# A change to a kernel

A Trainium2 kernel in raw Bass. Each change is traced through the code before it is run; then its result is given, and at the end why.

## The inputs

The reference program's inputs, by name, type and shape:

~~~text
L0_attn_x: float32 [8, 1024, 256]
L0_attn_Wq: float32 [256, 256]
L0_attn_bq: float32 [256]
L0_attn_Wk: float32 [256, 256]
L0_attn_bk: float32 [256]
L0_attn_Wv: float32 [256, 256]
L0_attn_bv: float32 [256]
L0_attn_Wo: float32 [256, 256]
L0_attn_bo: float32 [256]
L0_attn_g1: float32 [256]
L0_attn_b1: float32 [256]
L0_attn_W1: float32 [256, 1024]
L0_attn_c1: float32 [1024]
L0_attn_W2: float32 [1024, 256]
L0_attn_c2: float32 [256]
L0_attn_g2: float32 [256]
L0_attn_b2: float32 [256]
L0_ffn_gate_w: float32 [8, 256]
L0_ffn_expert_w: float32 [8, 256, 256]
~~~

## The kernel

This version passes the check below. Parts that the changes do not touch are left out, as marked.

~~~python
from contextlib import ExitStack
import concourse.bass as bass
from concourse import mybir
from concourse.alu_op_type import AluOpType as ALU
ACT = mybir.ActivationFunctionType
F32 = mybir.dt.float32
F16 = mybir.dt.float16
BF16 = mybir.dt.bfloat16
AX = mybir.AxisListType
P = 128
W = 64
HD = 16
WS = 16.0
# ... lines 14 to 16 left out
LEAD = 18
MAX_AT = {10: 2, 16: 3}
# ... lines 19 to 21 left out
    def __init__(self, sem, per, credit=0):
        self.sem, self.per, self.credit = sem, per, credit
    def at(self, b, k):
        return b * self.per + (k + self.credit)
def build(nc, x, Wq, bq_c, Wk, bk_c, Wv, bv, Wo, bo, g1_c, b1, W1, c1_c, W2, c2, g2, b2, gateT, expT, b1_c, g1_row, out):
    NB, S, D = x.shape
    F = W1.shape[1]
    E = gateT.shape[1]
    H = D // HD
    T = S // P
    DC = D // P
    FC = F // P
    HALF = S // 2
    TH = T // 2
    G = H // 4
    STEPS = G * T
# ... lines 38 to 43 left out
    WIN = 3 * W
# ... lines 45 to 47 left out
    RUN = 3
# ... lines 49 to 62 left out
    def tiles_at(t):
        return range(max(0, 2 * t - (2 * T - NT)), 2 * t + 2 - (2 * T - NT))
    with ExitStack() as ctx:
        def sb(name, shape, dt):
            return ctx.enter_context(nc.sbuf_tensor(name, shape, dt))
        def count(name, per, credit=0):
            return Count(ctx.enter_context(nc.semaphore(name)), per, credit)
# ... lines 70 to 76 left out
        w1_h, w1_l = sb("w1_h", [P, DC, F], F16), sb("w1_l", [P, DC, F], F16)
        w2_h, w2_l = sb("w2_h", [P, FC, D], F16), sb("w2_l", [P, FC, D], F16)
# ... lines 79 to 81 left out
        c1c = sb("c1c", [P, FC], F32)
        bc = sb("bc", [P, 6, D], F32)
        iota8 = sb("iota8", [P, E], F32)
        before = sb("before", [P, P], F16)
# ... lines 86 to 88 left out
        neghalf = sb("neghalf", [P, T], F32)
# ... lines 90 to 92 left out
        res_r = sb("res_r", [P, T, D], F32)
# ... lines 94 to 103 left out
        sc = sb("sc", [P, T, E], F32)
        oh = sb("oh", [P, T, E], F32)
        oh2 = sb("oh2", [P, max(T, E), E], F32)
        cnt = oh2[:, 0:E, :]
        oh16 = sb("oh16", [P, T + 1, E], F16)
        tiles = sb("tiles", [P, 3, E], F32)
        own = sb("own", [P, NT, E - 1], F32)
# ... lines 111 to 114 left out
        rec = sb("rec", [P, T, H], F32)
        st = sb("st", [P, 3, T, 6], F32)
        mv = sb("mv", [P, 3, T, 2], F32)
# ... lines 118 to 123 stand in the diff
        oT = pool0[:, :, :, :].rearrange("p a c t -> p (a c t)").bitcast(F32).rearrange("p (g t) -> p g t", g=G)
        prob = pool2[:, :].rearrange("p (s h q) -> p s h q", s=3, h=4)
        n1 = pool2[:, 0:T * D].rearrange("p (t d) -> p t d", t=T)
        g32 = pool2[:, T * D:T * D + 2 * HALF].rearrange("p (s t) -> p s t", s=2)
        stage = pool2[:, :]
        rows = pool2[:, (T + 2) * D:(T + 3) * D]
        xs_h, xs_l = (pool2[:, (T + 2 + i) * D:(T + 3 + i) * D].bitcast(F16).rearrange("p (s c q) -> p s c q", s=2, c=DC) for i in range(2))
        xs = xn[:, 0:2 * RUN, :]
        ys = xn[:, 2 * RUN:T, :]
        attn = g32[:, 0, :].rearrange("p (s d) -> p s d", s=2)
        aT = g32[:, 1, :].rearrange("p (s c q) -> p s c q", s=2, c=DC)
# ... lines 135 to 140 stand in the diff
        prep = count("prep", 0)
        pprep = count("pprep", 0)
        prep_mm = count("prep_mm", 0)
        x_in = count("x_in", 16)
        bn0, ag0, ve0, rs0, nm0 = (count(n, k) for n, k in (("bn0", T), ("ag0", T), ("ve0", 1), ("rs0", 1), ("nm0", 1)))
# ... lines 146 to 152 stand in the diff
        scat = count("scat", 16 * T)
        xs_in = [count(f"xs_in{i}", 16 * ((NT // RUN + 1 - i) // 2)) for i in range(2)]
        y_st = [count(f"y_st{i}", 16 * ((NT + 1 - i) // 2)) for i in range(2)]
# ... lines 156 to 163 left out
        S_ps, mx = count("S_ps", 2 * STEPS), count("mx", 2 * STEPS)
# ... lines 165 to 167 left out
        ST_ps, ex_done, masked, pv = (count(n, k) for n, k in (("ST_ps", 2 * STEPS), ("exp_done", 2 * STEPS), ("masked", 2 * STEPS - len(SHARED)), ("pv", STEPS)))
# ... lines 169 to 171 left out
        r1, bn1, ag1, ve1, rs1, nm1, n1_rdy = (count(n, k) for n, k in (("r1", T), ("bn1", T), ("ag1", T), ("ve1", 2), ("rs1", 2), ("nm1", 2), ("n1_rdy", T)))
        nT_ps, nT_h, nT_l = count("nT_ps", 4), count("nT_h", 4), count("nT_l", 4)
        u_ps, gel, g_hi, g_lo = (count(n, 2 * FC) for n in ("u_ps", "gel", "g_hi", "g_lo"))
        h_rdy = count("h_rdy", 2 * T)
        f_ps, bn2, ag2, ve2, rs2, f1 = (count(n, T) for n in ("f_ps", "bn2", "ag2", "ve2", "rs2", "f1"))
        r2 = count("r2", T, credit=1)
        f2 = count("f2", T, credit=TH + 1)
        passed = ctx.enter_context(nc.semaphore("passed"))
# ... lines 180 to 189 left out
        def _(sp):
            def c_in(src, p=P):
                return src.rearrange("(c p) d -> p c d", p=p)
            def load_weights_a():
# ... lines 194 to 197 left out
                ):
                    sp.dma_start(dst, src).then_inc(wa_in.sem, 16)
            def load_weights_b():
# ... lines 201 to 208 left out
                ):
                    sp.dma_start(dst, src).then_inc(wb_in.sem, 16)
            def load_x(b, first=False):
                if not first:
                    sp.wait_ge(res_st.sem, res_st.at(b, 0))
                    sp.sem_inc(passed, 1)
# ... lines 215 to 223 left out
            def stack_loads(b, i, first=False):
                c, qk = divmod(i, 2)
                if not first and qk == 0:
                    sp.wait_ge(ST_ps.sem, ST_ps.at(b - 1, 4 * T * (c + 1)))
                    sp.sem_inc(passed, 1)
                sp.wait_ge(pair_st[i % 2].sem, pair_st[i % 2].at(b, 48 * (i // 2 + 1)))
                for a in range(2):
                    dst = k_s[:, 4 * c:4 * c + 4, :] if qk else q_s[:, 8 * c + a:8 * c + 8:2, :]
# ... lines 232 to 242 left out
            def load_sorted(b, g):
                if g == 0:
                    sp.wait_ge(scat.sem, scat.at(b, 16 * T))
                    sp.sem_inc(passed, 1)
                    sp.wait_ge(res_p.sem, res_p.at(b, 3 * T))
                if g >= 2:
                    sp.wait_ge(xs_ps.sem, xs_ps.at(b, RUN * (g - 1)))
                sp.dma_start(xs[:, g % 2 * RUN:g % 2 * RUN + RUN, :],
                             xs_dram[g * RUN * P:(g + 1) * RUN * P, :].rearrange("(t p) d -> p t d", p=P)).then_inc(xs_in[g % 2].sem, 16)
# ... lines 252 to 265 left out
            def load_res(b):
                sp.wait_ge(res_st.sem, res_st.at(b, 16))
                sp.sem_inc(passed, 1)
                sp.wait_ge(out_st.sem, out_st.at(b, 0))
                sp.dma_start(res_r[:, :, :], res_dram[b]).then_inc(res_in.sem, 16)
# ... lines 271 to 282 left out
            def store_out(b):
                sp.wait_ge(f2.sem, f2.at(b, T))
# ... lines 285 to 318 left out
        def _(pool):
# ... lines 320 to 356 left out
            for a in range(2):
# ... lines 358 to 360 left out
                part = mask[rows_a, :, 0, :]
                step(nc.gpsimd.affine_select(out=part, in_=part, compare_op=ALU.is_ge, fill=NEG, base=0,
                                             pattern=[[0, 3], [1, W]], channel_multiplier=-1))
                part = mask[rows_a, :, 1, :]
# ... lines 365 to 417 left out
            def send(b):
                for t in range(T):
                    if t == 0:
                        pool.wait_ge(route.sem, route.at(b, ROUTE_POS))
                        pool.sem_inc(passed, 1)
                    nc.gpsimd.indirect_dma_start(out=xs_dram[:, :], out_offset=bass.IndirectOffsetOnAxis(ap=pos[:, t:t + 1], axis=0),
                                                 in_=xn[:, t, :], in_offset=None).then_inc(scat.sem, 16)
            def fetch(b, last):
                pool.wait_ge(kept.sem, kept.at(b, 1))
                pool.sem_inc(passed, 1)
                for sent in y_st:
                    pool.wait_ge(sent.sem, sent.at(b + 1, 0))
                    pool.sem_inc(passed, 1)
                if not last:
                    pool.wait_ge(res_st.sem, res_st.at(b + 1, 16))
                    pool.sem_inc(passed, 1)
# ... lines 434 to 436 left out
            def add_fetched(b):
                pool.wait_ge(res_in.sem, res_in.at(b, 16))
                pool.sem_inc(passed, 1)
                pool.wait_ge(y_in.sem, y_in.at(b, 16 * T))
                for t in range(T):
                    nc.gpsimd.tensor_tensor(res_r[:, t, :], res_r[:, t, :], x_sb[:, t, :], ALU.add).then_inc(res_y.sem, 1)
# ... lines 443 to 472 left out
        def _(dve):
# ... lines 474 to 510 left out
            def bn(b, i, t, src, bnc, k):
                nc.vector.bn_stats(st[:, i, t, :], src).then_inc(bnc.sem, 1)
            def c1_tile(b, t):
                if t == 0:
                    dve.wait_ge(x_in.sem, x_in.at(b, 16))
                    dve.sem_inc(passed, 1)
                bn(b, 0, t, x_sb[:, t, :], bn0, t)
            def c1_stage(b):
                dve.wait_ge(bn0.sem, bn0.at(b, T))
                dve.sem_inc(passed, 1)
                for t in range(T):
                    nc.vector.bn_aggr(mv[:, 0, t, :], st[:, 0, t, :]).then_inc(ag0.sem, 1)
                dve.wait_ge(ag0.sem, ag0.at(b, T))
                nc.vector.tensor_scalar(ve[:, 0, :], mv[:, 0, :, 1], EPS, None, ALU.add).then_inc(ve0.sem, 1)
            def xn_tile(b, t, first=False):
                if t == 0:
# ... lines 527 to 530 left out
                    if not first:
                        for sent in y_st:
                            dve.sem_inc(passed, 1)
                            dve.wait_ge(sent.sem, sent.at(b, 0))
                        dve.sem_inc(passed, 1)
                nc.vector.tensor_scalar(xn[:, t, :], x_sb[:, t, :], rs[:, 0, t:t + 1], nm[:, 0, t:t + 1],
                                        ALU.mult, ALU.add).then_inc(xn_rdy.sem, 1)
            def xn_low(b, u):
# ... lines 539 to 541 left out
                nc.vector.tensor_tensor(tr_l[:, c, s], MB[u % 2][:, :], tr_h[:, c, s], ALU.subtract).then_inc(xT_l.sem, 1)
            def n1_low(b, u):
# ... lines 544 to 546 left out
                nc.vector.tensor_tensor(tr_l[:, c, s], MB[u % 2][:, :], tr_h[:, c, s], ALU.subtract).then_inc(nT_l.sem, 1)
            def qk_low(b, u):
                o, hf = u % 4 // 2 * 2 + u // 4, u % 2
                dve.wait_ge(qk_hi.sem, qk_hi.at(b, u + 1))
                s = slice(hf * HALF, hf * HALF + HALF)
                nc.vector.scalar_tensor_tensor(out=qk_l[:, o, s], in0=QB[u % 2][:, :], scalar=bqk[:, o:o + 1],
                                               in1=qk_h[:, o, s], op0=ALU.add, op1=ALU.subtract).then_inc(qk_lo.sem, 1)
            def v_out(b, t):
                dve.wait_ge(v_ps.sem, v_ps.at(b, t + 1))
                nc.vector.scalar_tensor_tensor(
# ... lines 557 to 565 stand in the diff
                                        ALU.is_ge).then_inc(onehot.sem, 1)
                dve.wait_ge(onehot.sem, onehot.at(b, 2))
                iota_b = iota8[:, :].unsqueeze(1).broadcast_to([P, T, E])
# ... lines 569 to 572 left out
                nc.vector.tensor_tensor(oh[:, :, :], iota_b, mx8[:, 1, :].unsqueeze(2).broadcast_to([P, T, E]),
# ... lines 574 to 576 left out
            ranked = OB[0][:, 0:(T + 1) * E].rearrange("p (t e) -> p t e", e=E)
            def routing_tiles(b):
                dve.wait_ge(rank_ps.sem, rank_ps.at(b, 1))
                nc.vector.tensor_tensor(cnt, ranked[:, T, :].unsqueeze(2).broadcast_to([P, E, E]),
                                             full[:, :].unsqueeze(1).broadcast_to([P, E, E]), ALU.is_gt).then_inc(route.sem, 1)
                dve.wait_ge(route.sem, route.at(b, 1))
                nc.vector.tensor_reduce(tiles[:, 0, :], cnt, AX.X, ALU.add).then_inc(route.sem, 1)
                dve.wait_ge(route.sem, route.at(b, 2))
                nc.vector.tensor_tensor(cnt, tiles[:, 0:1, :].broadcast_to([P, E, E]), upto[:, :, :], ALU.mult).then_inc(route.sem, 1)
                dve.wait_ge(route.sem, route.at(b, 3))
                nc.vector.tensor_reduce(tiles[:, 1, :], cnt, AX.X, ALU.add).then_inc(route.sem, 1)
                dve.wait_ge(route.sem, route.at(b, 4))
                nc.vector.tensor_tensor(tiles[:, 2, :], tiles[:, 1, :], tiles[:, 0, :], ALU.subtract).then_inc(route.sem, 1)
            def routing_positions(b):
                dve.wait_ge(route.sem, route.at(b, 5))
                nc.vector.scalar_tensor_tensor(out=oh2[:, 0:T, :], in0=tiles[:, 2:3, :].broadcast_to([P, T, E]), scalar=float(P),
                                                    in1=ranked[:, 0:T, :], op0=ALU.mult, op1=ALU.add).then_inc(route.sem, 1)
                dve.wait_ge(route.sem, route.at(b, 6))
                nc.vector.tensor_tensor(oh2[:, 0:T, :], oh2[:, 0:T, :], oh[:, :, :], ALU.mult).then_inc(route.sem, 1)
                dve.wait_ge(route.sem, route.at(b, 7))
                nc.vector.tensor_reduce(posf[:, :], oh2[:, 0:T, :], AX.X, ALU.add).then_inc(route.sem, 1)
                dve.wait_ge(route.sem, route.at(b, 8))
                nc.vector.tensor_copy(pos[:, :], posf[:, :]).then_inc(route.sem, 1)
            def routing_experts(b):
                nc.vector.tensor_tensor(own[:, :, :], tiles[:, 1:2, 0:E - 1].broadcast_to([P, NT, E - 1]),
                                             tile_no[:, :].unsqueeze(2).broadcast_to([P, NT, E - 1]), ALU.is_le).then_inc(route.sem, 1)
                dve.wait_ge(route.sem, route.at(b, 10))
                nc.vector.tensor_reduce(tef[:, :], own[:, :, :], AX.X, ALU.add).then_inc(route.sem, 1)
                dve.wait_ge(route.sem, route.at(b, 11))
                nc.vector.tensor_copy(te[:, :], tef[:, :]).then_inc(route.sem, 1)
            def keep_positions(b):
                nc.vector.tensor_copy(pos_y[:, :], posf[:, :]).then_inc(kept.sem, 1)
            def xs_low(b, i):
                dve.wait_ge(xs_hi.sem, xs_hi.at(b, i + 1))
                nc.vector.tensor_tensor(xs_l[:, i % 2, :, :], TB[i % 2][:, 0:D].rearrange("p (c q) -> p c q", c=DC),
                                        xs_h[:, i % 2, :, :], ALU.subtract).then_inc(xs_lo.sem, 1)
            def maxima(b, j):
                g, t = divmod(j, T)
                for n, par in enumerate((1, 0)):
                    dve.wait_ge(S_ps.sem, S_ps.at(b, 2 * j + n + 1))
                    dve.sem_inc(passed, 1)
                    nc.vector.tensor_reduce(m_sb[:, 4 * g + par:4 * g + 4:2, t],
                                            SB[par][:, 0:2 * WIN].rearrange("p (h c) -> p h c", h=2), AX.X, ALU.max).then_inc(mx.sem, 1)
            def max_cols(b, g):
                dve.wait_ge(mT_ps.sem, mT_ps.at(b, g + 1))
                nc.vector.tensor_scalar(mT[:, g, :], XB[g][0:4 * T, 0:P], -1.0 / KONE, None,
                                        ALU.mult).then_inc(mT_ev.sem, 1)
# ... lines 624 to 636 left out
            def b_sum(b, t):
                dve.wait_ge(wo_ps.sem, wo_ps.at(b, t + 1))
                nc.vector.tensor_tensor(n1[:, t, :], OB[t % 2][:, 0:D], xnbo[:, t, :], ALU.add).then_inc(r1.sem, 1)
                dve.wait_ge(r1.sem, r1.at(b, t + 1))
                bn(b, 1, t, n1[:, t, :], bn1, t)
            def n1_stats(b, hf):
                dve.wait_ge(bn1.sem, bn1.at(b, hf * TH + TH))
                dve.sem_inc(passed, 1)
                for t in range(hf * TH, hf * TH + TH):
                    nc.vector.bn_aggr(mv[:, 1, t, :], st[:, 1, t, :]).then_inc(ag1.sem, 1)
                dve.wait_ge(ag1.sem, ag1.at(b, hf * TH + TH))
                s = slice(hf * TH, hf * TH + TH)
                nc.vector.tensor_scalar(ve[:, 1, s], mv[:, 1, s, 1], EPS, None, ALU.add).then_inc(ve1.sem, 1)
            def n1_shift(b, hf):
                s = slice(hf * TH, hf * TH + TH)
                dve.wait_ge(rs1.sem, rs1.at(b, hf + 1))
                nc.vector.scalar_tensor_tensor(out=nm[:, 1, s], in0=mv[:, 1, s, 0], scalar=-1.0, in1=rs[:, 1, s],
                                               op0=ALU.mult, op1=ALU.mult).then_inc(nm1.sem, 1)
            def b_stage(b, last):
                dve.wait_ge(res_p.sem, res_p.at(b, 3 * T))
                dve.sem_inc(passed, 1)
                for s in range(T + 4):
                    if s < T:
                        normalize(b, s)
                        if not last:
                            v_out(b + 1, s)
                    if s >= 4:
# ... lines 664 to 697 stand in the diff
                if not last:
                    maxima(b + 1, 0)
                    routing_tiles(b + 1)
# ... lines 701 to 705 left out
                for u in range(2 * FC):
# ... lines 707 to 712 left out
                dve.sem_inc(passed, 1)
                dve.wait_ge(h_rdy.sem, h_rdy.at(b, 2 * T))
                dve.sem_inc(passed, 1)
                for t in range(T):
# ... lines 717 to 731 stand in the diff
                    c1_stage(b + 2)
            def turn(b, last):
                for k in range(STEPS + LAG):
                    if k in MAX_AT:
                        max_cols(b, MAX_AT[k])
                    if 1 <= k and k - 1 + LEAD < STEPS:
                        maxima(b, k - 1 + LEAD)
                    if k in SHARED:
                        band(b, k)
                    if XN_AT <= k < XN_AT + TH and not last:
# ... lines 742 to 794 left out
        def _(act):
            def high(hi, src):
                nc.scalar.activation(hi, src, ACT.Copy, scale=WS).then_inc(prep_hi.sem, 1)
# ... lines 798 to 812 left out
            def n1_tiles(b, hf):
                act.wait_ge(nm1.sem, nm1.at(b, hf + 1))
                for t in range(hf * TH, hf * TH + TH):
                    nc.scalar.activation(n1[:, t, :], n1[:, t, :], ACT.Identity, bias=nm[:, 1, t:t + 1],
                                         scale=rs[:, 1, t:t + 1]).then_inc(n1_rdy.sem, 1)
            def xn_high(b, u):
                hf, c = divmod(u, DC)
                act.wait_ge(xT_ps.sem, xT_ps.at(b, u + 1))
                nc.scalar.activation(tr_h[:, c, hf * HALF:hf * HALF + HALF], MB[u % 2][:, :], ACT.Copy).then_inc(xT_h.sem, 1)
            def n1_high(b, u):
                hf, c = divmod(u, DC)
                act.wait_ge(nT_ps.sem, nT_ps.at(b, u + 1))
                nc.scalar.activation(tr_h[:, c, hf * HALF:hf * HALF + HALF], MB[u % 2][:, :], ACT.Copy).then_inc(nT_h.sem, 1)
            def qk_high(b, u):
                o, hf = u % 4 // 2 * 2 + u // 4, u % 2
# ... lines 828 to 833 stand in the diff
                                     ACT.Copy).then_inc(xs_hi.sem, 1)
            def y_out(b, i):
                act.wait_ge(y_ps.sem, y_ps.at(b, i + 1))
                act.sem_inc(passed, 1)
                if i >= 2:
                    act.wait_ge(y_st[i % 2].sem, y_st[i % 2].at(b, 16 * (i // 2)))
# ... lines 840 to 846 stand in the diff
                for par in range(2):
                    act.wait_ge(ST_ps.sem, ST_ps.at(b, 2 * k + par + 1))
                    nc.scalar.activation(prob[:, (k + 2) % 3, par::2, :], TB[par][:, :].rearrange("p (h q) -> p h q", h=2),
                                         ACT.Exp, scale=EXP_SCALE).then_inc(ex_done.sem, 1)
            def heads_out(b, g, hf):
                act.wait_ge(pv.sem, pv.at(b, T * g + (5 if hf == 0 else T)))
                nc.scalar.activation(oT[:, g, hf * HALF:hf * HALF + HALF], OB[hf][:, :], ACT.Copy).then_inc(oT_ev.sem, 1)
            def gelu_high(b, u):
                hf, c = divmod(u, FC)
                if u == FC and b < NB - 1:
                    for stored in pair_st:
# ... lines 858 to 864 stand in the diff
                        exps(b, k)
                    if k >= LAG + 5 and (k - LAG) % T == 5:
                        heads_out(b, (k - LAG) // T, 0)
# ... lines 868 to 871 left out
                    if not last:
                        for third in thirds_at(k):
# ... lines 874 to 880 stand in the diff
                    nc.scalar.activation(aT[:, t % 2, :, :], TB[t % 2][:, 0:DC * P].rearrange("p (c q) -> p c q", c=DC),
                                         ACT.Copy).then_inc(aT_ev.sem, 1)
# ... lines 883 to 886 left out
                for u in range(2 * FC):
                    if u == 1:
                        for i in range(2, 4):
                            n1_high(b, i)
                    c = u % FC
# ... lines 892 to 915 stand in the diff
                for i in tiles_at(t):
                    xs_high(0, i)
                for i in tiles_at(t):
                    y_out(0, i)
            act.wait_ge(prep.sem, N_PREP)
            for b in range(NB - 1):
                turn(b, False)
            turn(NB - 1, True)
        @block.tensor
        def _(pe):
            pe.sem_inc(f2.sem, f2.credit)
            pe.sem_inc(r2.sem, r2.credit)
            def b1_w1():
                pe.wait_ge(wb_in.sem, 16 * N_WB)
                for f in range(FC):
                    for c in range(DC):
                        mm = nc.tensor.matmul(MB[0][:, f:f + 1], SW1[:, c, f * P:f * P + P], cols[:, 1, c:c + 1],
                                              start=(c == 0), stop=(c == DC - 1))
                mm.then_inc(prep_mm.sem, 1)
            def triple(dst, lh, ll, rh, rl, start, stop):
                n = len(lh)
                for c in range(n):
                    nc.tensor.matmul(dst, lh[c], rh[c], start=start and c == 0, stop=False)
                    nc.tensor.matmul(dst, lh[c], rl[c], start=False, stop=False)
                for c in range(n):
                    mm = nc.tensor.matmul(dst, ll[c], rh[c], start=False, stop=stop and c == n - 1)
                return mm
            def transposes(src, u, ps):
                hf, c = divmod(u, DC)
                for tt in range(TH):
                    mm = nc.tensor.transpose(MB[u % 2][:, tt * P:tt * P + P], src[:, hf * TH + tt, c * P:c * P + P], ident[:, :])
                mm.then_inc(ps.sem, 1)
            def xn_transposes(b, u, first=False):
                pe.wait_ge(xn_rdy.sem, xn_rdy.at(b, TH * (u // DC) + TH))
# ... lines 950 to 954 left out
            def qk_third(b, u, part):
                o, hf = u % 4 // 2 * 2 + u // 4, u % 2
                dst = QB[u % 2][:, :]
                f = slice(o * P, o * P + P)
                s = slice(hf * HALF, hf * HALF + HALF)
                if part == 0:
# ... lines 961 to 966 left out
                if part < 2:
                    nc.tensor.matmul(dst, wqk_h[:, part, f], tr_h[:, part, s], start=part == 0, stop=False)
                    nc.tensor.matmul(dst, wqk_h[:, part, f], tr_l[:, part, s], start=False, stop=False)
                else:
                    nc.tensor.matmul(dst, wqk_l[:, 0, f], tr_h[:, 0, s], start=False, stop=False)
# ... lines 972 to 978 stand in the diff
                mm = triple(VB[t % 2][:, 0:D + E], [tr_h[:, c, s] for c in range(DC)], [tr_l[:, c, s] for c in range(DC)],
                            [wvg_h[:, c] for c in range(DC)], [wvg_l[:, c] for c in range(DC)], True, True)
                mm.then_inc(v_ps.sem, 1)
            def ranks(b, first=False):
                pe.wait_ge(onehot.sem, onehot.at(b, 6))
                if not first:
                    pe.wait_ge(r1.sem, r1.at(b - 1, T))
                nc.tensor.matmul(OB[0][:, 0:(T + 1) * E], before[:, :], oh16[:, :, :].rearrange("p t e -> p (t e)"),
                                 start=True, stop=True)
                for t in range(T):
                    mm = nc.tensor.matmul(OB[0][:, (t + 1) * E:(T + 1) * E], ones16[:, :],
                                          oh16[:, t:t + 1, :].broadcast_to([P, T - t, E]), start=False, stop=True,
                                          skip_group_check=True)
                mm.then_inc(rank_ps.sem, 1)
            def sorted_transposes(b, i):
                if i % RUN == 0:
                    g = i // RUN
                    pe.wait_ge(xs_in[g % 2].sem, xs_in[g % 2].at(b, 16 * (g // 2 + 1)))
                if i >= 2:
                    pe.wait_ge(y_ev.sem, y_ev.at(b, i - 1))
                for c in range(DC):
                    mm = nc.tensor.transpose(TB[i % 2][:, c * P:c * P + P], xs[:, i % (2 * RUN), c * P:c * P + P], ident[:, :])
                mm.then_inc(xs_ps.sem, 1)
            def sorted_expert(b, i):
                if i == 0:
                    pe.wait_ge(route.sem, route.at(b, 12))
                    pe.sem_inc(passed, 1)
                e = nc.values_load(te[0:1, i:i + 1], engines=[mybir.EngineType.PE], min_val=0, max_val=E - 1,
                                   skip_runtime_bounds_check_because="it counts how many of E - 1 experts end before the tile")
                pe.wait_ge(xs_lo.sem, xs_lo.at(b, i + 1))
                we = [[w[:, c, bass.ds(e, 1), :] for c in range(DC)] for w in (ex_h, ex_l)]
                mm = triple(TB[i % 2][:, 0:D], [xs_h[:, i % 2, c, :] for c in range(DC)], [xs_l[:, i % 2, c, :] for c in range(DC)],
                            we[0], we[1], True, True)
                mm.then_inc(y_ps.sem, 1)
            def edge(n):
                return 0 if n == 0 else 2 if n == 2 * T - 1 else 1
            def score_mm(out, n, j, par, i):
                g, t = divmod(j, T)
                h, r = 2 * g + i, slice(W * par, W * par + KW)
                q = W + (2 * t + n) * W
                return nc.tensor.matmul(out[W * n:W * n + W, i * WIN:i * WIN + WIN], q_s[r, 2 * h + par, q:q + W], k_s[r, h, q - W:q + 2 * W],
                                        start=i == 0, stop=False, skip_group_check=True)
            def score_t_mm(out, k, par, i):
                g, t = divmod(k, T)
                h = 2 * g + i
                return nc.tensor.matmul(out[:, i * QW:i * QW + QW], k_s[:, h, W + t * P:W + t * P + P], q_s[:, 2 * h + par, t * P:t * P + QW],
                                        start=True, stop=True)
            def mask_mm(out, n, t, par):
                r = slice(W * par, W * par + W)
                band = mask[r, edge(2 * t + n), :, :].unsqueeze(1).broadcast_to([W, 2, 2, W])
                dst = out[W * n:W * n + W, 0:2 * WIN].rearrange("p (h c k) -> p h c k", h=2, c=3)[:, :, 0::2, :]
                return nc.tensor.matmul(dst, ident16[r, :], band, start=False, stop=True, skip_group_check=True)
# ... lines 1031 to 1037 stand in the diff
                if j == 2 * T and par == 1:
                    pe.wait_ge(stack[1].sem, stack[1].at(b, 64))
                    pe.sem_inc(passed, 1)
                if not first or u >= 2:
                    pe.wait_ge(mx.sem, mx.at(b, u - 1))
                    pe.sem_inc(passed, 1)
            def scores(b, j, first=False):
                for par in (1, 0):
                    scores_wait(b, j, par, first)
                t = j % T
                for i in range(2):
                    for n in range(2):
                        for par in (1, 0):
                            score_mm(SB[par], n, j, par, i)
                for n in range(2):
                    for par in (1, 0):
# ... lines 1054 to 1067 stand in the diff
                    pe.wait_ge(xT_l.sem, xT_l.at(b + 1, 3))
                nc.tensor.transpose(XB[g][0:4 * T, 0:P], m_sb[:, 4 * g:4 * g + 4, :].rearrange("p h t -> p (h t)"),
                                    ident[:, :]).then_inc(mT_ps.sem, 1)
            def scores_t(b, k, par):
                g, t = divmod(k, T)
                u = 2 * k + par
                if k == 0 and par == 0:
                    pe.wait_ge(y_ev.sem, y_ev.at(b, NT))
                    pe.sem_inc(passed, 1)
                if t == 0 and par == 0:
                    pe.wait_ge(mrow[g % 2].sem, mrow[g % 2].at(b, 32 * (g // 2 + 1)))
                    pe.sem_inc(passed, 1)
                if u >= 2:
                    pe.wait_ge(ex_done.sem, ex_done.at(b, u - 1))
                    pe.sem_inc(passed, 1)
                for i in range(2):
                    mm = score_t_mm(TB[par], k, par, i)
                mm.then_inc(ST_ps.sem, 1)
            def values(b, k):
                g, t = divmod(k, T)
                shared = len([i for i in SHARED if i <= k])
                pe.wait_ge(masked.sem, masked.at(b, 2 * k + 2 - shared))
                if k in SHARED:
# ... lines 1091 to 1097 stand in the diff
                if t == TH - 1 and g:
                    pe.wait_ge(oT_ev.sem, oT_ev.at(b, 2 * g))
                lo, hi = max(0, t * P - W), min(S, t * P + P + W)
                for hf in range(2):
                    a, z = max(lo, hf * HALF), min(hi, hf * HALF + HALF)
                    if a >= z:
                        continue
                    first = t == 0 if hf == 0 else t == TH - 1
                    last = t == TH if hf == 0 else t == T - 1
                    for hl in range(4):
                        q0 = a - (t * P - W)
                        mm = nc.tensor.matmul(OB[hf][32 * hl:32 * hl + 32, a - hf * HALF:z - hf * HALF],
                                              v_a[:, t, 4 * g + hl, :], prob[:, (k + 2) % 3, hl, q0:q0 + z - a],
                                              start=first, stop=last, skip_group_check=True)
                mm.then_inc(pv.sem, 1)
            def b_stage(b, last):
                if not last:
                    v_tile(b + 1, 0)
                for s in range(T + 4):
                    if s < T:
                        t = s
                        if t % TH == 0:
                            pe.wait_ge(oT_ev.sem, oT_ev.at(b, 2 * G - 1 + t // TH))
# ... lines 1121 to 1127 left out
                        for g in range(G):
                            mm = nc.tensor.transpose(MB[t % 2][:, g * P:g * P + P], oT[:, g, t * P:t * P + P], ident[:, :])
                        mm.then_inc(t1_ps.sem, 1)
                        if t + 1 < T and not last:
                            v_tile(b + 1, t + 1)
                    if 2 <= s < T + 2:
# ... lines 1134 to 1137 left out
                        for c in range(DC):
                            mm = nc.tensor.transpose(TB[t % 2][:, c * P:c * P + P], attn[:, t % 2, c * P:c * P + P], ident[:, :])
                        mm.then_inc(t2_ps.sem, 1)
                    if s >= 4:
                        t = s - 4
                        pe.wait_ge(aT_ev.sem, aT_ev.at(b, t + 1))
                        if t >= 2:
                            pe.wait_ge(r1.sem, r1.at(b, t - 1))
                        for c in range(DC):
                            mm = nc.tensor.matmul(OB[t % 2][:, 0:D], aT[:, t % 2, c, :], wo[:, c, :], start=(c == 0), stop=(c == DC - 1))
                        mm.then_inc(wo_ps.sem, 1)
            def n1_transposes(b, u, last=False):
                if u % DC == 0:
                    pe.wait_ge(n1_rdy.sem, n1_rdy.at(b, TH * (u // DC) + TH))
                if u >= 2:
                    pe.wait_ge(nT_l.sem, nT_l.at(b, u - 1))
                transposes(n1, u, nT_ps)
# ... lines 1155 to 1179 stand in the diff
                if not last:
                    scores(b + 1, 0)
                for u in range(2 * FC):
                    w1_unit(b, u, last)
                    if u == 0:
# ... lines 1185 to 1188 left out
                        if not last:
                            scores(b + 1, 1)
# ... lines 1191 to 1221 stand in the diff
                        values(b, k - LAG)
                b_stage(b, last)
# ... lines 1224 to 1228 left out
            for u in range(8):
                for part in range(3):
                    qk_third(0, u, part)
# ... lines 1232 to 1287 left out
~~~

## The check

Each version is built for the chip and then run in the instruction-level simulator with its race detector on. The run must end, and the outputs must be finite and agree with the reference within bounds. A version can fail by a data race, a semaphore race, a deadlock, NaN or inf, wrong values, a read of memory that it has not written, or a refusal by the build. The simulator fills memory that was never written with NaN and refuses most reads of bytes that still belong to an earlier tile.

## Change 1, to the kernel above

~~~diff
--- before.py
+++ after.py
@@ -118,6 +118,7 @@
         ve = sb("ve", [P, 3, T], F32)
         rs = sb("rs", [P, 3, T], F32)
         nm = sb("nm", [P, 2, T], F32)
+        scr = sb("scr", [P, 2], F32)
         qk_h, qk_l = pool1[:, 0], pool1[:, 1]
         gH = [pool0[:, 0], pool1[:, 0].rearrange("p a (c t) -> p (a c) t", c=2)]
         gL = [pool0[:, 1], pool1[:, 1].rearrange("p a (c t) -> p (a c) t", c=2)]
@@ -135,6 +136,7 @@
         bank = [ctx.enter_context(nc.psum_tensor(f"bank{i}", [P, 512], F32)) for i in range(8)]
         SB, TB, OB, MB = bank[0:2], bank[2:4], bank[4:6], bank[6:8]
         QB, VB = MB, SB
+        UB = [OB[1], TB[1], TB[0]]
         XB = [MB[0], MB[1], MB[0], SB[1]]
         wa_in, wb_in = count("wa_in", 0), count("wb_in", 0)
         prep_hi = count("prep_hi", 0)
@@ -146,7 +148,7 @@
         xn_rdy = count("xn_rdy", T)
         xT_ps, xT_h, xT_l = count("xT_ps", 4), count("xT_h", 4), count("xT_l", 4)
         qk_ps, qk_hi, qk_lo = count("qk_ps", 8), count("qk_hi", 8), count("qk_lo", 8)
-        v_ps, v_ev = count("v_ps", T), count("v_ev", 2 * T)
+        v_ps, v_ev, sc_ev = count("v_ps", T), count("v_ev", T), count("sc_ev", T)
         onehot = count("onehot", 6)
         kept = count("kept", 1)
         rank_ps, route = count("rank_ps", 1), count("route", 12)
@@ -557,9 +559,8 @@
                     out=v_a[:, t, :, 0:HD], in0=VB[t % 2][:, 0:D].rearrange("p (h d) -> p h d", h=H),
                     scalar=1.0 / WS, in1=bc[:, 1, :].rearrange("p (h d) -> p h d", h=H),
                     op0=ALU.mult, op1=ALU.add).then_inc(v_ev.sem, 1)
-                nc.vector.tensor_copy(sc[:, t, :], VB[t % 2][:, D:D + E]).then_inc(v_ev.sem, 1)
             def one_hot(b):
-                dve.wait_ge(v_ev.sem, v_ev.at(b, 2 * T))
+                dve.wait_ge(sc_ev.sem, sc_ev.at(b, T))
                 nc.vector.tensor_reduce(mx8[:, 0, :], sc[:, :, :], AX.X, ALU.max).then_inc(onehot.sem, 1)
                 dve.wait_ge(onehot.sem, onehot.at(b, 1))
                 nc.vector.tensor_tensor(oh[:, :, :], sc[:, :, :], mx8[:, 0, :].unsqueeze(2).broadcast_to([P, T, E]),
@@ -664,34 +665,39 @@
                         b_sum(b, s - 4)
                     if s == T - 1:
                         n1_stats(b, 0)
+                    if s == T:
+                        n1_shift(b, 0)
                 n1_stats(b, 1)
-                n1_shift(b, 0)
                 if not last:
                     one_hot(b + 1)
                 n1_shift(b, 1)
+            def f_tile(t):
+                return n1[:, t, :] if t < T - 1 else xs[:, 2 * RUN - 1, :]
             def f_stats(b, t):
+                f = f_tile(t)
                 dve.wait_ge(f_ps.sem, f_ps.at(b, t + 1))
-                nc.vector.scalar_tensor_tensor(out=n1[:, t, :], in0=OB[t % 2][:, 0:D], scalar=1.0 / WS, in1=n1[:, t, :],
+                nc.vector.scalar_tensor_tensor(out=f, in0=OB[t % 2][:, 0:D], scalar=1.0 / WS, in1=n1[:, t, :],
                                                op0=ALU.mult, op1=ALU.add).then_inc(r2.sem, 1)
                 dve.wait_ge(r2.sem, r2.at(b, t + 1))
-                bn(b, 2, t, n1[:, t, :], bn2, t)
+                bn(b, 2, t, f, bn2, t)
                 dve.wait_ge(bn2.sem, bn2.at(b, t + 1))
                 dve.sem_inc(passed, 1)
                 nc.vector.bn_aggr(mv[:, 2, t, :], st[:, 2, t, :]).then_inc(ag2.sem, 1)
                 dve.wait_ge(ag2.sem, ag2.at(b, t + 1))
                 nc.vector.tensor_scalar(ve[:, 2, t:t + 1], mv[:, 2, t, 1:2], EPS, None, ALU.add).then_inc(ve2.sem, 1)
             def f_out(b, t):
-                nc.vector.scalar_tensor_tensor(out=n1[:, t, :], in0=n1[:, t, :], scalar=mv[:, 2, t, 0:1],
+                f = f_tile(t)
+                nc.vector.scalar_tensor_tensor(out=f, in0=f, scalar=mv[:, 2, t, 0:1],
                                                in1=bc[:, 2, :], op0=ALU.subtract, op1=ALU.mult).then_inc(f1.sem, 1)
                 dve.wait_ge(f1.sem, f1.at(b, t + 1))
                 dve.sem_inc(passed, 1)
                 dve.wait_ge(rs2.sem, rs2.at(b, t + 1))
-                nc.vector.scalar_tensor_tensor(out=res_r[:, t, :], in0=n1[:, t, :], scalar=rs[:, 2, t:t + 1],
+                nc.vector.scalar_tensor_tensor(out=res_r[:, t, :], in0=f, scalar=rs[:, 2, t:t + 1],
                                                in1=res_r[:, t, :], op0=ALU.mult, op1=ALU.add).then_inc(f2.sem, 1)
             def gelu_low(b, u):
                 hf, c = divmod(u, FC)
                 dve.wait_ge(g_hi.sem, g_hi.at(b, u + 1))
-                nc.vector.tensor_tensor(gL[hf][:, c, :], g32[:, u % 2, :], gH[hf][:, c, :], ALU.subtract).then_inc(g_lo.sem, 1)
+                nc.vector.tensor_tensor(gL[hf][:, c, :], UB[u % 3][:, :], gH[hf][:, c, :], ALU.subtract).then_inc(g_lo.sem, 1)
             def d_stage(b, last):
                 for u in range(2):
                     n1_low(b, u)
@@ -717,15 +723,15 @@
                     for i in tiles_at(t):
                         if not last:
                             xs_low(b + 1, i)
+                    if t >= TH and b < NB - 2:
+                        for i in range(2 * (t - TH), 2 * (t - TH) + 2):
+                            c1_tile(b + 2, i)
                     f_stats(b, t)
                     if not last:
                         if t in (1, 7):
                             max_cols(b + 1, t // 7)
                         maxima(b + 1, LEAD - T + t)
                     f_out(b, t)
-                    if t >= TH and b < NB - 2:
-                        for i in range(2 * (t - TH), 2 * (t - TH) + 2):
-                            c1_tile(b + 2, i)
                 if not last:
                     keep_positions(b + 1)
                 if b < NB - 2:
@@ -828,6 +834,9 @@
                 act.wait_ge(qk_ps.sem, qk_ps.at(b, u + 1))
                 nc.scalar.activation(qk_h[:, o, hf * HALF:hf * HALF + HALF], QB[u % 2][:, :], ACT.Identity,
                                      bias=bqk[:, o:o + 1]).then_inc(qk_hi.sem, 1)
+            def gate_out(b, t):
+                act.wait_ge(v_ps.sem, v_ps.at(b, t + 1))
+                nc.scalar.activation(sc[:, t, :], VB[t % 2][:, D:D + E], ACT.Copy).then_inc(sc_ev.sem, 1)
             def xs_high(b, i):
                 act.wait_ge(xs_ps.sem, xs_ps.at(b, i + 1))
                 nc.scalar.activation(xs_h[:, i % 2, :, :], TB[i % 2][:, 0:D].rearrange("p (c q) -> p c q", c=DC),
@@ -840,7 +849,10 @@
                 nc.scalar.activation(ys[:, i % 2, :], TB[i % 2][:, 0:D], ACT.Copy, scale=1.0 / WS).then_inc(y_ev.sem, 1)
             def exps(b, k):
                 if k in (1, 2):
-                    act.wait_ge(f2.sem, f2.at(b, -TH if k == 1 else 0))
+                    act.wait_ge(f2.sem, f2.at(b, -TH if k == 1 else -1))
+                    act.sem_inc(passed, 1)
+                if k == 2:
+                    act.wait_ge(r2.sem, r2.at(b, 0))
                     act.sem_inc(passed, 1)
                 if k >= 3:
                     act.wait_ge(pv.sem, pv.at(b, k - 2))
@@ -858,7 +870,7 @@
                         act.wait_ge(stored.sem, stored.at(b + 1, 96))
                         act.sem_inc(passed, 1)
                 act.wait_ge(gel.sem, gel.at(b, u + 1))
-                nc.scalar.activation(gH[hf][:, c, :], g32[:, u % 2, :], ACT.Copy).then_inc(g_hi.sem, 1)
+                nc.scalar.activation(gH[hf][:, c, :], UB[u % 3][:, :], ACT.Copy).then_inc(g_hi.sem, 1)
             def turn(b, last):
                 for k in range(STEPS + LAG):
                     if k < STEPS:
@@ -874,7 +886,14 @@
                             if third % 3 == 2:
                                 qk_high(b + 1, third // 3)
                 heads_out(b, G - 1, 1)
-                for t in range(T):
+                for s in range(T + 2):
+                    if s < T and not last:
+                        gate_out(b + 1, s)
+                    if s == T - 1:
+                        nc.scalar.activation(scr[:, 1:2], neghalf[:, 0:1], ACT.Gelu_apprx_tanh)
+                    t = s - 2
+                    if t < 0:
+                        continue
                     act.wait_ge(t2_ps.sem, t2_ps.at(b, t + 1))
                     if t >= 2:
                         act.wait_ge(wo_ps.sem, wo_ps.at(b, t - 1))
@@ -892,24 +911,24 @@
                     if u:
                         gelu_high(b, u - 1)
                     act.wait_ge(u_ps.sem, u_ps.at(b, u + 1))
-                    if u >= 2:
-                        act.wait_ge(g_lo.sem, g_lo.at(b, u - 1))
-                    nc.scalar.activation(g32[:, u % 2, :], TB[u % 2][:, :], ACT.Gelu_apprx_tanh, bias=c1c[:, c:c + 1],
+                    nc.scalar.activation(UB[u % 3][:, :], UB[u % 3][:, :], ACT.Gelu_apprx_tanh, bias=c1c[:, c:c + 1],
                                          scale=1.0 / WS).then_inc(gel.sem, 1)
                 gelu_high(b, 2 * FC - 1)
                 if not last:
-                    act.wait_ge(g_lo.sem, g_lo.at(b, 2 * FC))
-                    act.sem_inc(passed, 1)
                     for t in range(T):
                         for i in tiles_at(t):
                             xs_high(b + 1, i)
                         for i in tiles_at(t):
                             y_out(b + 1, i)
+                        if t == T - 2:
+                            nc.scalar.activation(scr[:, 0:1], neghalf[:, 0:1], ACT.Exp)
             weights_a()
             for u in range(4):
                 xn_high(0, u)
             for u in range(8):
                 qk_high(0, u)
+            for t in range(T):
+                gate_out(0, t)
             weights_b()
             act.wait_ge(prep.sem, N_PREP_D)
             for t in range(T):
@@ -972,7 +991,8 @@
                     nc.tensor.matmul(dst, wqk_l[:, 1, f], tr_h[:, 1, s], start=False, stop=True).then_inc(qk_ps.sem, 1)
             def v_tile(b, t, first=False):
                 if t >= 2:
-                    pe.wait_ge(v_ev.sem, v_ev.at(b, 2 * (t - 1)))
+                    pe.wait_ge(v_ev.sem, v_ev.at(b, t - 1))
+                    pe.wait_ge(sc_ev.sem, sc_ev.at(b, t - 1))
                 elif t == 1 and not first:
                     pe.wait_ge(mT_ev.sem, mT_ev.at(b - 1, G))
                 s = slice(t * P, t * P + P)
@@ -1031,7 +1051,9 @@
             def scores_wait(b, j, par, first=False):
                 u = 2 * j + (1 if par == 0 else 0)
                 if j == 0 and par == 1:
-                    pe.wait_ge(v_ev.sem, v_ev.at(b, 2 * T))
+                    pe.wait_ge(v_ev.sem, v_ev.at(b, T))
+                    pe.sem_inc(passed, 1)
+                    pe.wait_ge(sc_ev.sem, sc_ev.at(b, T))
                     pe.sem_inc(passed, 1)
                     pe.wait_ge(stack[0].sem, stack[0].at(b, 64))
                     pe.sem_inc(passed, 1)
@@ -1054,14 +1076,6 @@
                         mm = mask_mm(SB[par], n, t, par)
                         if n == 1:
                             mm.then_inc(S_ps.sem, 1)
-            def scores_half(b, j, par):
-                scores_wait(b, j, par)
-                for i in range(2):
-                    for n in range(2):
-                        score_mm(SB[par], n, j, par, i)
-                for n in range(2):
-                    mm = mask_mm(SB[par], n, j % T, par)
-                mm.then_inc(S_ps.sem, 1)
             def max_cols(b, g):
                 pe.wait_ge(mx.sem, mx.at(b, 2 * T * (g + 1)))
                 if g == 2 and b < NB - 1:
@@ -1091,7 +1105,7 @@
                     pe.sem_inc(passed, 1)
                     pe.wait_ge(masked_v.sem, masked_v.at(b, shared))
                 if k == 0:
-                    pe.wait_ge(v_ev.sem, v_ev.at(b, 2 * T))
+                    pe.wait_ge(v_ev.sem, v_ev.at(b, T))
                     pe.wait_ge(r2.sem, r2.at(b, 0))
                 if t == 0 and g:
                     pe.wait_ge(oT_ev.sem, oT_ev.at(b, 2 * g - 1))
@@ -1155,25 +1169,35 @@
             def w1_unit(b, u, last):
                 hf, f = divmod(u, FC)
                 pe.wait_ge(nT_l.sem, nT_l.at(b, DC * hf + DC))
-                if u >= 2:
-                    pe.wait_ge(gel.sem, gel.at(b, u - 1))
+                if u == 0:
+                    pe.wait_ge(r1.sem, r1.at(b, T))
+                if u >= 3:
+                    pe.wait_ge(g_lo.sem, g_lo.at(b, u - 2))
                 s = slice(hf * HALF, hf * HALF + HALF)
                 fs = slice(f * P, f * P + P)
-                mm = triple(TB[u % 2][:, :], [w1_h[:, c, fs] for c in range(DC)], [w1_l[:, c, fs] for c in range(DC)],
+                mm = triple(UB[u % 3][:, :], [w1_h[:, c, fs] for c in range(DC)], [w1_l[:, c, fs] for c in range(DC)],
                             [tr_h[:, c, s] for c in range(DC)], [tr_l[:, c, s] for c in range(DC)], True, True)
                 mm.then_inc(u_ps.sem, 1)
-            def w2_tile(b, t, last):
+            def w2_part(b, t, part, last):
                 hf = t // TH
-                pe.wait_ge(g_lo.sem, g_lo.at(b, FC * (hf + 1)))
-                if t >= 2:
-                    pe.wait_ge(r2.sem, r2.at(b, t - 1))
-                elif t == 0 and not last:
-                    pe.wait_ge(route.sem, route.at(b + 1, 6))
+                if part == 0:
+                    pe.wait_ge(g_lo.sem, g_lo.at(b, FC * (hf + 1)))
+                    if t >= 2:
+                        pe.wait_ge(r2.sem, r2.at(b, t - 1))
+                    elif t == 1:
+                        pe.wait_ge(g_lo.sem, g_lo.at(b, 2 * FC))
+                    elif not last:
+                        pe.wait_ge(route.sem, route.at(b + 1, 6))
                 dst = OB[t % 2][:, 0:D]
                 s = slice(t % TH * P, t % TH * P + P)
-                mm = triple(dst, [gH[hf][:, f, s] for f in range(FC)], [gL[hf][:, f, s] for f in range(FC)],
-                            [w2_h[:, f] for f in range(FC)], [w2_l[:, f] for f in range(FC)], True, True)
-                mm.then_inc(f_ps.sem, 1)
+                if part < 2:
+                    for f in range(part * FC // 2, part * FC // 2 + FC // 2):
+                        nc.tensor.matmul(dst, gH[hf][:, f, s], w2_h[:, f], start=f == 0, stop=False)
+                        nc.tensor.matmul(dst, gH[hf][:, f, s], w2_l[:, f], start=False, stop=False)
+                else:
+                    for f in range(FC):
+                        mm = nc.tensor.matmul(dst, gL[hf][:, f, s], w2_h[:, f], start=False, stop=f == FC - 1)
+                    mm.then_inc(f_ps.sem, 1)
             def d_stage(b, last):
                 for u in range(2):
                     n1_transposes(b, u, last)
@@ -1191,31 +1215,42 @@
                     if u in W1_STEPS and not last:
                         scores(b + 1, 2 + W1_STEPS.index(u))
                 for t in range(T):
-                    for i in tiles_at(t):
-                        if not last:
+                    if last:
+                        for part in range(3):
+                            w2_part(b, t, part, last)
+                    elif t < T - 1:
+                        for i in tiles_at(t):
                             if i == 0:
-                                pe.wait_ge(gel.sem, gel.at(b, 2 * FC))
+                                pe.wait_ge(g_lo.sem, g_lo.at(b, 2 * FC - 1))
                             sorted_transposes(b + 1, i)
-                    w2_tile(b, t, last)
-                    for i in tiles_at(t):
-                        if not last:
+                        for part in range(3):
+                            w2_part(b, t, part, last)
+                        for i in tiles_at(t):
                             sorted_expert(b + 1, i)
-                    if not last:
-                        if t in (1, 7):
-                            max_cols(b + 1, t // 7)
+                        if t == 1:
+                            max_cols(b + 1, 0)
+                        scores(b + 1, LEAD - T + t)
+                    else:
+                        for part, i in enumerate(tiles_at(t)):
+                            sorted_transposes(b + 1, i)
+                            w2_part(b, t, part, last)
+                        for i in tiles_at(t):
+                            sorted_expert(b + 1, i)
+                        max_cols(b + 1, 1)
+                        w2_part(b, t, 2, last)
                         scores(b + 1, LEAD - T + t)
             def turn(b, last):
                 for k in range(STEPS + LAG):
-                    if k in MAX_AT:
-                        max_cols(b, MAX_AT[k])
                     for par in range(2):
                         if k < STEPS:
                             scores_t(b, k, par)
                         if not last:
                             for third in list(thirds_at(k))[par:par + 1]:
                                 qk_third(b + 1, *divmod(third, 3))
-                        if 1 <= k and k - 1 + LEAD < STEPS:
-                            scores_half(b, k - 1 + LEAD, 1 - par)
+                    if 1 <= k and k - 1 + LEAD < STEPS:
+                        scores(b, k - 1 + LEAD)
+                    if k in MAX_AT:
+                        max_cols(b, MAX_AT[k])
                     if XT_AT <= k < XT_AT + 4 and not last:
                         xn_transposes(b + 1, k - XT_AT)
                     if k >= LAG:
~~~

### Trace

1. The hunks, in order.
 - `scr` [P,2] F32 is new in SBUF.
 - `UB = [OB[1], TB[1], TB[0]]` names banks 5, 3, 2.
 - `v_ev` becomes T per turn, and `sc_ev` (T) is new.
 - The gate copy `VB[t%2][:, D:D+E]` to `sc` leaves DVE for ACT (`gate_out`).
 - `n1_shift(b,0)` moves up to s == T.
 - `f_tile(7)` becomes `xs[:, 5, :]`.
 - `gelu_low`, `gelu_high` and GELU itself work on `UB[u%3]` in PSUM.
 - `c1_tile` moves ahead of `f_stats`.
 - `exps` waits f2 at -1 plus r2 at 0.
 - ACT's b-stage is staggered by two. Two dummy activations write `scr`.
 - `v_tile`, `scores_wait` and `values` take new counts.
 - `scores_half` is gone, and `scores` is used in the turn.
 - `w1_unit` waits r1 and g_lo. `w2_tile` is split in three parts.
 - PE's `max_cols` moves after `scores`.

2. Sizes. tr_h has four units, so DC = 2 and D = 256. The 16 heads give G = 4. T = 8 gives 32 steps. `gH[1]` is four rows of 1024 split in two, so FC = 8. With NT = 15, `tiles_at(0)` = {0} and `tiles_at(7)` = {13,14}. The 15 tiles make five groups of RUN = 3.

3. Does the UB ring overwrite a live bank? Unit 0 writes bank 5, whose last reader is `b_sum` of tile 7, and `r1.at(b, T)` covers it. Units 1 and 2 write TB[1] and TB[0]. Their aT readers are covered by `aT_ev.at(b, t + 1)` in the PE b-stage up to 8. Unit 3 waits g_lo 1, so `gelu_low(0)` is done. Unit 15 returns to bank 5 with g_lo 13 (units 0 to 12), and its previous user is unit 12. GELU writes fp32 in place, which is legal for ScalarE. The high copy waits gel, and the low subtraction waits g_hi. The ring closes.

4. Leaving the ring: `sorted_transposes(0)` writes TB[0], last used by unit 14, and waits g_lo 15. Tile 1 uses TB[1], last used by unit 13, and is covered too. W2 tile 0 uses OB[0] and keeps its route wait. Tile 1 uses OB[1] and waits g_lo 16, which includes unit 15. The removed ACT wait on g_lo 16 protected g32, and PE's waits stand in front of TB now.

5. W2 parts: part 0 runs f 0..3 with start only at f = 0, part 1 runs 4..7, and part 2 stops at f = 7. All stay in one bank, and other matmuls between them target TB. At t = 7 the order is transpose 13, part 0, transpose 14, part 1, experts 13 and 14, `max_cols(1)`, part 2. Transpose 14 needs y_ev 13, which `y_out(12)` gave at t = 6. DVE runs xs_low 13 and 14 before `f_stats(7)`, so the experts do not wait on f_ps. `max_cols(1)` needs mx 32, given at t = 5. No cycle here.

6. `f_tile(7)` is xn slot 5. Its last sorted tile is 11, transposed at t = 6, and f_ps 8 follows on PE. Group 4 uses slots 0..2. The next `xn_tile` write is on DVE after f_out. Prob slot 1 covers n1 tiles 4..7. Step k = 2 waits for seven f2, plus all r2 for tile 7's last n1 read. At b = 0 these are f2 >= 4 against a credit of 5, and r2 >= 1 against a credit of 1. That holds.

7. Turn order: at k = 10 DVE waits mT_ps before `maxima(27)`. PE runs `scores(27)` before `max_cols(2)`, and it needs mx 53 and 54, which are j = 26, done at k = 9. Step 16 has no scores left, since 33 is not below 32. Bodies of `thirds_at` and the first waits of `qk_third` are left out, so nothing is charged there. `scores` signals par 1, then par 0, which is the order `maxima` reads.

8. ACT's b-stage: `gate_out(b+1, s)` needs v_tile(s), which PE issues at its step s-1. The aT of tile s-2 needs PE step s. PE's `v_tile(t)` needs sc_ev t-1, so gate s = t-2. No cycle. Rewriting `sc` comes a turn after `one_hot` read it. `neghalf` is a prepared constant, and nobody reads `scr`.

9. `n1_shift(b,0)` at s = 8 needs rs1 1, whose source ve1 1 came at s = 7. ACT then normalizes n1 tiles 0..3, whose bn reads are complete. The `c1_tile` move crosses only f_stats, maxima and f_out of one t; the x load's full wait list is partly left out.

10. Who else reads the V bank while `gate_out` does? DVE has `dve.wait_ge(v_ps.sem, v_ps.at(b, t + 1))` and then reads `VB[t % 2][:, 0:D]`. ACT has `act.wait_ge(v_ps.sem, v_ps.at(b, t + 1))` and then reads `VB[t % 2][:, D:D + E]`. For t = 0 both wait for the same value and both touch SB[0], all 128 partitions. Columns 0..255 and 256..263 sit in one 2 KiB bank. Neither waits on v_ev or sc_ev; only PE does, before v_tile(2). At b = 0 the pairs t = 0..7 repeat this. The Trainium skill's PSUM page states that ScalarE read against VectorE read on one bank and quadrant raises `PSUM_COLLISION`, disjoint columns included. Before the change both reads were in DVE's queue.

11. Are other ACT and DVE pairs open like this? `qk_low` waits qk_hi, `xs_low` waits xs_hi, and `gelu_low` waits g_hi. Each printed pair is serialized, so the gate read stands alone.

12. Weighing: buffer reuse, counts and queue orders close on the printed lines. The unordered pair in step 10 starts on one semaphore value and is met at the first V tile. Its only doubt is whether the detector reports two reads. The forecast is a PSUM bank conflict between `gate_out` and `v_out`, held with moderate confidence.

Verdict before the run: it fails with a data race (chance of passing: 47 in 100).

### Result

The version failed with a data race.

~~~text
PsumBankConflict: PSUM bank conflict (core 0): DVE READ(bank0) and the earlier Activation READ(bank0) both use PSUM bank 0, partitions 0-31, and nothing orders them: the earlier instruction is Activation instruction #19 and engine DVE is only synchronized with Activation instructions through #18.
Prior Instruction I-8082 : ACT Activation wait:S[v_ps]>=1 out=[dt.float32@sc_set:[[64, 128], [1, 8]]] in=[dt.float32@bank0_set+256:[[512, 128], [1, 8]], 0, 1, 0] func=ActivationFunctionType.Copy  update:S[sc_ev]++1
Current Instruction I-3235 : DVE TensorScalarPtr wait:S[v_ps]>=1 out=[dt.float32@v_a_set:[[4096, 128], [32, 16], [1, 16]]] in=[dt.float32@bank0_set:[[512, 128], [1, 256]], 0.0625, dt.float32@bc_set+256:[[1536, 128], [1, 256]]] op0=AluOpType.mult reverse0=False op1=AluOpType.add reverse1=False apply_transpose=False is_tensor_scalar_addr=False is_scalar_tensor_tensor=True is_tensor_tensor_scan=False negate_second_output=False  update:S[v_ev]++1
~~~

## Trying a fix

Step 10 found this fault: Activation's #19 is `gate_out(0, 0)`, the DVE read is `v_out(0, 0)`, both released by `S[v_ps]>=1` on bank0. The repair must order the pair; `gate_out` waiting on `v_ev` covers every tile, since `v_out` follows `v_ps`.

~~~diff
--- before.py
+++ after.py
@@ -836,5 +836,5 @@
                                      bias=bqk[:, o:o + 1]).then_inc(qk_hi.sem, 1)
             def gate_out(b, t):
-                act.wait_ge(v_ps.sem, v_ps.at(b, t + 1))
+                act.wait_ge(v_ev.sem, v_ev.at(b, t + 1))
                 nc.scalar.activation(sc[:, t, :], VB[t % 2][:, D:D + E], ACT.Copy).then_inc(sc_ev.sem, 1)
             def xs_high(b, i):
~~~

The V bank is read by DVE, then by ACT, and `v_tile(t + 2)` still waits for both. `v_ev` gains one per tile, so t + 1 is exact. In the b-stage, `v_out(b + 1, s)` depends on ACT's copies of earlier tiles only, so no cycle appears. The remaining risk is a second fault in the reordered turn, the W1 ring or left-out lines that the first conflict hid. Chance of passing: 77 in 100.

The patched version passed the check.

The run confirms that `v_ev` orders each pair; the patched version was not run on a chip. The patch cures the fault and keeps every part of the change. Both reads use one bank, so no permitted overlap of the two is lost. The forecast's "ACT's copies of earlier tiles only" is false: PE's b-stage also waits for `oT_ev`, which `heads_out` gives before ACT's loop. Its claim of no cycle passes over left-out lines, `normalize` among them. No other printed place needs mending.

## Why change 1 failed

The rule is the PSUM skill page's, and the simulator applies it: two engines on one bank and quadrant collide, reads included, even at disjoint columns. A shared wait for the producer orders each reader after PE and neither after the other. Before the change the `v_out` wait was the same, but both reads stood in DVE's own strict FIFO queue.

A chip would be harmed too when the reads overlap: the page measured `PSUM_COLLISION`, status 1004 and mostly wrong data for this pair of readers. This kernel on a chip is not run.

The trace in hindsight. Step 10 decided it, and what it says of the two reads holds. Its "only PE does" overlooks DVE's own `sc_ev` wait in `one_hot`, which comes after the `v_out` reads and so orders none of the pairs. Two other details are false, without effect on the forecast. Step 5 says that the other matmuls between the W2 parts target TB, but at t = 7 `max_cols(b + 1, 1)` writes `XB[1]`, which is `MB[1]`; that is still not the bank of the W2 sum. Step 9 says that the `c1_tile` move crosses only `f_stats`, `maxima` and `f_out`, but at t = 7 it also crosses DVE's `max_cols`. Step 12's doubt, "whether the detector reports two reads", is settled: it does. Step 7 left `thirds_at` and the first waits of `qk_third` open and step 9 the full wait list of the x load, because those lines are left out. The patched version keeps the other changes, so the simulator found no fault in them.

To carry over. When one of two accesses to a PSUM bank, a read included, moves to another engine, check that semaphore waits order the two wherever they share a bank and quadrant; waiting on the same producer count, or using disjoint columns, does not separate them.
